# A change to a kernel

A Trainium2 kernel in raw Bass. Each change is traced through the code before it is run; then its result is given, and at the end why.

## The inputs

From the reference program:

~~~python
kernel_name = 'mk_gnn_resnorm_d1_gnn_r32_4e9b6c'
_drawn_inputs = setup_inputs
def setup_inputs(seed: int=0):
    np.random.seed(seed)
    _w = jnp.asarray
    def _rec_inputs():
        import jax
        import jax.numpy as jnp
        _gk = jax.random.key(seed)
        x = -0.000202 + 1 * jax.random.normal(jax.random.fold_in(_gk, 1), (3125, 128), jnp.float32)
        _s = jax.random.randint(jax.random.fold_in(_gk, 2), (25000,), 0, 3125, jnp.int32)
        _d = jax.random.randint(jax.random.fold_in(_gk, 3), (25000,), 0, 3125, jnp.int32)
        _loop = jnp.arange(3125, dtype=jnp.int32)
        src = jnp.concatenate([_s, _d, _loop])
        dst = jnp.concatenate([_d, _s, _loop])
        _o = jnp.argsort(dst, stable=True)
        src = src[_o]
        dst = dst[_o]
        edge_attr_128 = -8.513e-05 + 0.999844 * jax.random.normal(jax.random.fold_in(_gk, 12), (53125, 128), jnp.float32)
        return (x, src, dst, edge_attr_128)
    x, src, dst, edge_attr_128 = _rec_inputs()
    def _L0_gnn_setup():
        import jax, jax.numpy as jnp
        import numpy as np
        N_NODES = 50000
        N_EDGES = 20000
        EMB = 128
        BN_EPS = 1e-05
        key = jax.random.key(seed)
        ks = jax.random.split(key, 8)
        node_feat = jax.random.normal(ks[0], (N_NODES, EMB), dtype=jnp.float32)
        edge_feat = jax.random.normal(ks[1], (N_EDGES, EMB), dtype=jnp.float32)
        src = jax.random.randint(ks[2], (N_EDGES,), 0, N_NODES, dtype=jnp.int64)
        dst = jax.random.randint(ks[3], (N_EDGES,), 0, N_NODES, dtype=jnp.int64)
        eps = jnp.zeros((1,), dtype=jnp.float32)
        W1 = jax.random.normal(ks[4], (EMB, 2 * EMB), dtype=jnp.float32) * (1.0 / np.sqrt(EMB))
        b1 = jnp.zeros((2 * EMB,), dtype=jnp.float32)
        gamma = jnp.ones((2 * EMB,), dtype=jnp.float32)
        beta = jnp.zeros((2 * EMB,), dtype=jnp.float32)
        W2 = jax.random.normal(ks[5], (2 * EMB, EMB), dtype=jnp.float32) * (1.0 / np.sqrt(2 * EMB))
        b2 = jnp.zeros((EMB,), dtype=jnp.float32)
        return {'node_feat': node_feat, 'edge_feat': edge_feat, 'src': src, 'dst': dst, 'eps': eps, 'W1': W1, 'b1': b1, 'gamma': gamma, 'beta': beta, 'W2': W2, 'b2': b2}
    _L0_gnn_all = _L0_gnn_setup()
    _L0_gnn_in = {k: v for k, v in _L0_gnn_all.items() if k in ('eps', 'W1', 'b1', 'gamma', 'beta', 'W2', 'b2')}
    del _L0_gnn_all
    return {'x': x, 'src': src, 'dst': dst, 'edge_attr_128': edge_attr_128, 'L0_gnn_eps': _L0_gnn_in['eps'], 'L0_gnn_W1': _L0_gnn_in['W1'], 'L0_gnn_b1': _L0_gnn_in['b1'], 'L0_gnn_gamma': _L0_gnn_in['gamma'], 'L0_gnn_beta': _L0_gnn_in['beta'], 'L0_gnn_W2': _L0_gnn_in['W2'], 'L0_gnn_b2': _L0_gnn_in['b2']}
def setup_inputs(seed=0):
    import zlib
    import numpy as np
    out = dict(_drawn_inputs(seed))
    spreads = {'L0_gnn_b1': (0.0, 0.1),
     'L0_gnn_gamma': (1.0, 0.2),
     'L0_gnn_beta': (0.0, 0.1),
     'L0_gnn_b2': (0.0, 0.1)}
    factors = {}
    for name, (base, spread) in spreads.items():
        noise = np.random.default_rng([zlib.crc32(name.encode()), seed]).standard_normal(out[name].shape)
        drawn = base * np.exp(spread * noise) if base else spread * noise
        out[name] = jnp.asarray(drawn.astype(out[name].dtype))
    for name, factor in factors.items():
        out[name] = (out[name] * factor).astype(out[name].dtype)
    return out
~~~

## The kernel

This version passes the check below. Parts that the changes do not touch are left out, as marked.

~~~python
from contextlib import ExitStack
import concourse.bass as bass
from concourse import mybir
ALU = mybir.AluOpType
ACT = mybir.ActivationFunctionType
AX_X = mybir.AxisListType.X
F32 = mybir.dt.float32
F16 = mybir.dt.float16
BF16 = mybir.dt.bfloat16
I32 = mybir.dt.int32
U32 = mybir.dt.uint32
P = 128
BANK = 512
LN_EPS = 1e-5
BN_EPS = 1e-5
ROWS = 2
GROUP = P * ROWS
WIN = 20
CHUNK = 3
STEPS_A = 12
ORDER = "CGCGCCGCGCCGCCGG"
LAG = 2
A_C = ORDER.count("C")
A_G = ORDER.count("G")
FILLS = ((3, 6), (6, 9), (9, 12))
B_C = 4
HALF = 4
RING = 4
RING_C = 3
SPARE = 72
PAD = 8192
PARTS = 3
def gnn_layer(nc, x, src, dst, edge, eps, w1, b1, gamma, beta, w2, b2, out):
    N, D = x.shape
    E = src.shape[0]
    H = w1.shape[1]
    HH = H // P
    NT = -(-N // P)
    NL = N - (NT - 1) * P
    NB = -(-N // BANK)
    Q = -(-E // (2 * GROUP))
    QW = 2 * GROUP
    QL = E - (Q - 1) * QW
    G = 2 * Q
    GL = E - (G - 1) * GROUP
    T = G * ROWS
    GC = STEPS_A * A_C
    GF = A_G
    CHUNKS = A_C // CHUNK
    STEP_W = A_C + A_G
    WA = GF
    WB = WA + STEPS_A * STEP_W
    GB = GC + GF + STEPS_A * A_G
    TILES = [-(-NT // (hi - lo)) for lo, hi in FILLS]
    NT_C = max(n * (hi - lo) for n, (lo, hi) in zip(TILES, FILLS))
    STARTS = [0] + [2 * ((lo * A_C * GROUP * N // E - SPARE // 2) // 2) for lo, hi in FILLS]
    CNT = 2 * -(-(-(-(GC - 1) * GROUP * N // E) + SPARE // 2 + WIN) // 2)
    SIZES = [hi - lo for lo, hi in zip(STARTS, STARTS[1:] + [CNT])]
    EARLY = list(range(STARTS[-1] // BANK))
    PLAIN = list(range(-(-CNT // BANK), NB - 1))
    BLOCKS = EARLY + PLAIN + list(range(len(EARLY), PLAIN[0])) + [NB - 1]
    LAST = 3
    KEYS = NT * WIN
    HJ = 2 * ROWS
    assert D == P and H == HH * P and GL > 0 and Q <= P and 4 * Q <= BANK and QW - QL <= GL
    assert A_G < G - GB < 2 * HALF + 2 and KEYS <= BANK and max(SIZES) <= BANK and NT == 4 * (NB - 1) + 1
    assert A_C == CHUNKS * CHUNK and A_C % RING_C == 0 and STEP_W % RING == 0 and HALF < A_G and RING_C < RING
    assert max(TILES) <= STEP_W and FILLS[-1][1] == STEPS_A and NT <= B_C * (G - GB - LAST) + 1
    place_c = [p for p in range(STEP_W) if ORDER[p] == "C"]
    place_g = [p for p in range(STEP_W) if ORDER[p] == "G"]
    def halves(n):
        return (0, HALF), (HALF, n)
    def width(b):
        return min(BANK, N - b * BANK)
    def rows_of(t):
        return NL if t == NT - 1 else P
    x_main = x[0:(NT - 1) * P, :].rearrange("(t p) d -> p t d", p=P)
    out_v = out[0:(NT - 1) * P, :].rearrange("(t p) d -> p t d", p=P)
    with ExitStack() as ctx:
        def sb(name, shape, dt=F32):
            return ctx.enter_context(nc.sbuf_tensor(name, shape, dt))
        def sem(name):
            return ctx.enter_context(nc.semaphore(name))
        big = sb("big", [P, NT_C * CNT // 2])
        at = [0]
        def part(n):
            v = big[:, at[0]:at[0] + n]
            at[0] += n
            assert at[0] <= NT_C * CNT // 2
            return v
        cnt = big[:, :].bitcast(F16).rearrange("p (t n) -> p t n", t=NT_C)
        cnt32 = big[:, :].rearrange("p (t n) -> p t n", t=NT_C)
        hT = part(HH * N).rearrange("p (h n) -> p h n", h=HH)
        oN = part(NT * D).rearrange("p (t d) -> p t d", d=D)
        hit_all = part(NB * BANK).rearrange("p (b n) -> p b n", b=NB)
# ... lines 96 to 100 left out
        T_SET = -(-at[0] // (CNT // 2))
        at[0] = 0
        xN = sb("xN", [P, NT, D])
        xp = sb("xp", [P, NT_C, PARTS, D], BF16)
        aggT = sb("aggT", [P, N + WIN])
        w1_sb = sb("w1_sb", [P, H])
# ... lines 107 to 109 left out
        ones = sb("ones", [P, P])
        zeros = sb("zeros", [P, P])
        diff = sb("diff", [P, P])
        ident = sb("ident", [P, P])
# ... lines 114 to 127 left out
        TESTS = 8 + len(FILLS)
# ... lines 129 to 143 left out
        hit_f = sb("hit_f", [P, A_G, ROWS, WIN])
# ... lines 145 to 162 left out
        ps = ctx.enter_context(nc.psum_tensor("ps", [P, 8, BANK], F32))
        SUMS = RING
# ... lines 165 to 197 left out
        s_hg = sem("s_hg")
# ... lines 199 to 203 left out
        s_ca = sem("s_ca")
        s_agg = sem("s_agg")
        s_blk = sem("s_blk")
        s_ba = sem("s_ba")
# ... lines 208 to 241 left out
        def load_firsts(eng, name, i):
            regs = [eng.alloc_register(f"{name}{n}") for n in range(STEP_W)]
            eng.load(regs, firsts_a[0:1, bass.ds(i * STEP_W, STEP_W)])
            return [nc.snap(r, donate=True, min_val=0, max_val=CNT - WIN if ORDER[(n - LAG) % STEP_W] == "C" else N - 1)
                    for n, r in enumerate(regs)]
        def upper(v):
            return v.bitcast(BF16).rearrange("p (c two) -> p c two", two=2)[:, :, 1]
# ... lines 249 to 256 left out
        def _(sp):
# ... lines 258 to 263 left out
            def chunk(c, a):
                sp.dma_start(ebuf[:, a, :, :], edge_g[:, bass.ds(c * CHUNK, CHUNK), :]).then_inc(s_edge[a], 16)
            def slot(g, k):
                sp.dma_start(egat[:, k, :], edge_g[:, bass.ds(g, 1), :].rearrange("p a c -> p (a c)")
                             ).then_inc(s_eg[k], 16)
# ... lines 269 to 275 left out
                def group(g):
                    sp.dma_start(ebuf[:, 0, 0, :], edge_g[:, g, :]).then_inc(s_ge, 16)
# ... lines 278 to 289 left out
            with sp.Else():
# ... lines 291 to 294 left out
                with sp.Fori(1, STEPS_A) as i:
                    for w in range(STEP_W):
                        if ORDER[w] == "G":
                            k = place_g.index(w)
                            sp.wait_ge(s_win, i * STEP_W + (WA - STEP_W + w + 1))
                            slot(i * A_G + (g0 + k), k)
                        elif place_c.index(w) % CHUNK == CHUNK - 1:
                            a = place_c.index(w) // CHUNK
                            sp.wait_ge(s_win, i * STEP_W + (WA - STEP_W + w + 1))
                            chunk(i * CHUNKS + a, a)
                sp.wait_ge(s_win, WB - STEP_W + place_c[CHUNK - 1] + 1)
                chunk(STEPS_A * CHUNKS, 0)
                for n in range(G - 1 - GB):
                    k = n % A_G
                    sp.wait_ge(s_win, WB - STEP_W + place_g[k] + 1 if n == k else WB + k + 1)
                    slot(GB + n, k)
                k = (G - 1 - GB) % A_G
                sp.wait_ge(s_win, WB + k + 1)
                sp.dma_start(egat[tail_r:tail_r + 1, k, 0:D], tail_1).then_inc(s_tail, 16)
                sp.dma_start(egat[0:tail_r, k, :], tail_v).then_inc(s_tail, 16)
# ... lines 315 to 325 left out
        def _(pool):
            nc.gpsimd.memset(xN[:, NT - 1, :], 0.0).then_inc(s_xz, 1)
            nc.gpsimd.iota(diff[:, :], [[1, P]], base=0, channel_multiplier=-1,
                           allow_small_or_imprecise_dtypes=True).then_inc(s_cst, 1)
            nc.gpsimd.memset(ones[:, :], 1.0).then_inc(s_cst, 1)
            nc.gpsimd.iota(iota_w[:, :, :], [[0, HALF * ROWS], [1, WIN]], base=0, channel_multiplier=0,
                           allow_small_or_imprecise_dtypes=True).then_inc(s_cst, 1)
            nc.gpsimd.iota(iota_k[:, :], [[1, KEYS]], base=0, channel_multiplier=0,
                           allow_small_or_imprecise_dtypes=True).then_inc(s_cst, 1)
            nc.gpsimd.iota(iota_b[:, :], [[1, BANK]], base=0, channel_multiplier=0,
                           allow_small_or_imprecise_dtypes=True).then_inc(s_cst, 1)
            pool.wait_ge(s_flag, 1)
            flag = pool.value_load(wide[0:1, 0:1], min_val=0, max_val=1)
            src_c = srci[:, :, :].rearrange("p q k -> p (q k)")
            def gather(to, ix, op=ALU.bypass):
                pool.sem_inc(s_go, 1)
                return nc.gpsimd.indirect_dma_start(to, None, x[:, :], bass.IndirectOffsetOnAxis(ap=ix, axis=0),
                                                    compute_op=op)
            with pool.If(flag != 0):
                with pool.Fori(0, G) as g:
                    pool.wait_ge(s_gm, g * 2)
                    nc.gpsimd.tensor_copy(idx[:, 0, 0:ROWS], src_c[:, bass.ds(g * ROWS, ROWS)]).then_inc(s_gx, 1)
                    pool.wait_ge(s_gx, g + 1)
                    for j in range(ROWS):
                        gather(grow[:, j, :], idx[:, 0, j:j + 1]).then_inc(s_gg, 16)
                    pool.wait_ge(s_gg, g * 32 + 32)
            with pool.Else():
                def stage(g, a, n, count):
                    nc.gpsimd.tensor_copy(idx[:, a, 0:n * ROWS], src_c[:, bass.ds(g * ROWS, n * ROWS)]).then_inc(s_ix, 1)
                    pool.wait_ge(s_ix, count)
                def rows(a, k, loaded):
                    pool.wait_ge(s_eg[k], loaded)
                    for j in range(ROWS):
                        n = (k - a * HALF) * ROWS + j
                        gather(egat[:, k, j * D:(j + 1) * D], idx[:, a, n:n + 1], ALU.add).then_inc(s_gat[k], 16)
                def landed(k, done):
                    pool.wait_ge(s_gat[k], done * 16 * ROWS)
                for a, (k0, k1) in enumerate(halves(GF)):
                    stage(GC + k0, a, k1 - k0, a + 1)
# ... lines 365 to 388 left out
        def _(act):
# ... lines 390 to 396 left out
            for k, v in enumerate((b1, gamma, beta)):
                act.dma_start(col[:, k, :], v.rearrange("(h p) -> p h", p=P),
                              allow_slow_non_contiguous=True).then_inc(s_w, 16)
            act.wait_ge(s_cst, 2)
            nc.scalar.activation(warm[0:1, 0:1], ones[0:1, 0:1], ACT.Sqrt).then_inc(s_r0, 1)
# ... lines 402 to 405 left out
            act.wait_ge(s_x, 32)
            nc.scalar.activation(xp[:, 0:NT, 0, :], hi_x, ACT.Copy).then_inc(s_xp, 1)
            act.wait_ge(s_e1, 2)
            for b in range(NB):
# ... lines 410 to 412 left out
            act.wait_ge(s_xr, 1)
            nc.scalar.activation(xp[:, 0:NT, 1, :], hi_r, ACT.Copy).then_inc(s_xp, 1)
            act.wait_ge(s_flag, 1)
            flag = act.value_load(wide[0:1, 0:1], min_val=0, max_val=1)
            with act.If(flag == 0):
                def places(c, r, made):
                    for j in range(ROWS):
                        if j == 0:
                            act.wait_ge(s_hl, made)
                        last = nc.scalar.activation(far[:, j, :], iota_k[:, 0:P], ACT.Abs,
                                                    bias=nlo_c[:, bass.ds(c * ROWS + j, 1)])
                    last.then_inc(s_far, 1)
                    act.wait_ge(s_far, made)
                    nc.scalar.activation(hit_l[:, r, :, :], far[:, :, :], ACT.Relu, bias=ones[:, 0:1],
                                         scale=-1.0).then_inc(s_hl, 1)
                def store(i, m, first):
                    act.wait_ge(s_cw, i * A_C + (m + 1 + RING_C))
                    act.wait_ge(s_cc, i * A_C + (m + 1))
                    nc.scalar.activation(cnt[:, 0:NT, bass.ds(first + 1, WIN - 1)],
                                         ps[:, m % RING_C, 0:KEYS].rearrange("p (t n) -> p t n", n=WIN)[:, :, 1:WIN],
                                         ACT.Copy).then_inc(s_cc, 1)
                nlo_c = nlo[:, :, :].rearrange("p q k -> p (q k)")
                act.wait_ge(s_rel, 5)
                for c in range(RING_C - 1):
                    places(c, c, c + 1)
                act.wait_ge(s_fa, STEP_W)
                with act.Fori(0, STEPS_A) as i:
                    firsts = load_firsts(act, "first_act", i)
                    for m in range(A_C):
                        if m >= 1:
                            store(i, m - 1, firsts[place_c[m - 1] + LAG])
                        act.wait_ge(s_cw, i * A_C + (m + RING_C))
                        places(i * A_C + (m + RING_C - 1), (m + RING_C - 1) % RING_C, i * A_C + (m + RING_C))
                    store(i, A_C - 1, firsts[place_c[A_C - 1] + LAG])
            act.wait_ge(s_xp, PARTS)
            for n in range(NB * HH):
                b, h = BLOCKS[n // HH], n % HH
# ... lines 450 to 474 left out
        def _(pe):
            pe.wait_ge(s_cst, 2)
            pe.wait_ge(s_endd, 4)
            nc.tensor.matmul(ps[:, 2, 0:4 * Q], ones[0:Q, :], endd[:, :, :].rearrange("q k r -> q (k r)"),
                             start=True, stop=True).then_inc(s_bc, 1)
            pe.wait_ge(s_id, 1)
            for n, (a, need, count) in enumerate(((srcf, s_src, 1), (dstm, s_q, 2), (keyf, s_q, 3), (lof, s_qs, 3))):
                pe.wait_ge(need, count)
                v = a.rearrange("q (h p j) -> q h j p", h=2, j=ROWS)
                for k in range(HJ):
                    last = nc.tensor.transpose(ps[:, 3 + n, k * Q:(k + 1) * Q], v[:, k // ROWS, k % ROWS, :],
                                               ident[0:Q, 0:Q])
                last.then_inc(s_turn, 1)
            pe.wait_ge(s_w, 112)
            nc.tensor.matmul(ps[:, 7, 0:D + 1], ones[0:1, :], row[0:1, :], start=True, stop=True).then_inc(s_b2e, 1)
            pe.wait_ge(s_x, 32)
            for b in range(NB):
                if b >= 2:
                    pe.wait_ge(s_xs, b - 1)
                for t in range(4 * b, min(4 * b + 4, NT)):
                    r = rows_of(t)
                    k = (t - 4 * b) * P
                    last = nc.tensor.transpose(ps[:, b % 2, k:k + r], xN[0:r, t, :], ident[0:r, 0:r])
                last.then_inc(s_xt, 1)
            pe.wait_ge(s_flag, 1)
            flag = pe.value_load(wide[0:1, 0:1], min_val=0, max_val=1)
# ... lines 501 to 503 left out
            def hidden(n0, n1):
                for n in range(n0, n1):
                    b, h = BLOCKS[n // HH], n % HH
                    pe.wait_ge(s_agg, n // HH + 1)
                    if n >= RING_C:
                        pe.wait_ge(s_hd, n - RING_C + 1)
                    nc.tensor.matmul(ps[:, n % RING_C, 0:width(b)], w1_sb[:, h * P:(h + 1) * P],
                                     aggT[:, b * BANK:b * BANK + width(b)], start=True, stop=True).then_inc(s_h, 1)
            FIRST_H = len(EARLY) * HH
            with pe.If(flag != 0):
                pe.wait_ge(s_cst, 5)
                for b in range(NB):
                    last = nc.tensor.matmul(ps[:, b, :], zeros[:, :], iota_b[:, :], start=True, stop=False,
                                            skip_group_check=True)
                last.then_inc(s_gp, 1)
                with pe.Fori(0, G) as g:
                    for j in range(ROWS):
                        pe.wait_ge(s_gh, g * ROWS + j + 1)
                        for b in range(NB):
                            last = nc.tensor.matmul(ps[:, b, :], msg[:, j, :], hit_all[:, b, :], start=False,
                                                    stop=False, skip_group_check=True)
                        last.then_inc(s_gp, 1)
                for b in range(NB):
                    last = nc.tensor.matmul(ps[:, b, :], zeros[:, :], iota_b[:, :], start=False, stop=True,
                                            skip_group_check=True)
                last.then_inc(s_gp, 1)
                pe.wait_ge(s_agg, NB)
                hidden(0, FIRST_H)
            with pe.Else():
                def edge_parts(v, rows_e, rest, last_part, h, start, stop):
                    for n, e in enumerate((upper(rows_e), upper(rest), last_part)):
                        last = nc.tensor.matmul(v, e, h, start=(start and n == 0), stop=(stop and n == 2))
                    return last
                def gathered(w, bank, k, landed):
                    pe.wait_ge(s_acc, w + 1)
                    pe.wait_ge(s_gat[k], landed)
                    for j in range(ROWS):
                        last = nc.tensor.matmul(ps[:, SUMS + bank, 0:WIN], egat[:, k, j * D:(j + 1) * D],
                                                hit_f[:, k, j, :], start=(j == 0), stop=(j == ROWS - 1))
                    last.then_inc(s_win, 1)
                def multiply(t, f):
                    for n in range(PARTS):
                        nc.tensor.matmul(ps[:, RING_C, 0:SIZES[f]],
                                         xp[:, bass.ds(t, 1), n, :].rearrange("p a d -> p (a d)"),
                                         cnt[:, bass.ds(t, 1), STARTS[f]:STARTS[f] + SIZES[f]].rearrange("p a n -> p (a n)"),
                                         start=False, stop=False, skip_group_check=True)
                def bracket(f, start):
                    return nc.tensor.matmul(ps[:, RING_C, 0:SIZES[f]], zeros[:, :].bitcast(BF16)[:, 0:P],
                                            cnt[:, 0, 0:SIZES[f]], start=start, stop=not start,
                                            skip_group_check=True)
                for k in range(GF):
                    if k % HALF == 0:
                        pe.wait_ge(s_hg, k // HALF + 1)
                    gathered(k, k % RING, k, 16 * ROWS)
                def step_a(i, f=None):
                    for w in range(STEP_W):
                        n = i * STEP_W + (WA + w)
                        bank = (WA + w) % RING
                        if f is not None and w < TILES[f]:
                            multiply(i * TILES[f] + (w - FILLS[f][0] * TILES[f]), f)
                        if ORDER[w] == "G":
                            k = place_g.index(w)
                            if k % HALF == 0:
                                pe.wait_ge(s_hg, i * 2 + (k // HALF + 3))
                            gathered(n, bank, k, i * (16 * ROWS) + 2 * 16 * ROWS)
                            continue
                        m = place_c.index(w)
                        a = m // CHUNK
                        if m % CHUNK == 0:
                            pe.wait_ge(s_hc, i * CHUNKS + (a + 1))
                            pe.wait_ge(s_ec, i * CHUNKS + (a + 1))
                            pe.wait_ge(s_edge[a], i * 16 + 16)
                        pe.wait_ge(s_acc, n + 1)
                        for j in range(ROWS):
                            d = slice(j * D, (j + 1) * D)
                            parts = (upper(ebuf[:, a, m % CHUNK, d]), upper(erest[:, a, m % CHUNK, d]),
                                     elast[:, a, m % CHUNK, d])
                            for q, e in enumerate(parts):
                                last = nc.tensor.matmul(ps[:, SUMS + bank, 0:WIN], e, hit[:, a, (m % CHUNK) * ROWS + j, :],
                                                        start=(j == 0 and q == 0),
                                                        stop=(j == ROWS - 1 and q == PARTS - 1))
                        last.then_inc(s_win, 1)
                        pe.wait_ge(s_hk, i * A_C + (m + 1))
                        pe.wait_ge(s_hl, i * A_C + (m + 2))
                        pe.wait_ge(s_ca, i * A_C + (m + 1))
                        for j in range(ROWS):
                            last = nc.tensor.matmul(ps[:, m % RING_C, 0:KEYS], hit_l[:, m % RING_C, j, :],
                                                    hit_k[:, m % RING_C, j, :], start=(j == 0), stop=(j == ROWS - 1))
                        last.then_inc(s_cw, 1)
                with pe.Fori(0, FILLS[0][0]) as i:
                    step_a(i)
                pe.wait_ge(s_cz, 4)
                pe.wait_ge(s_xp, PARTS)
                for f, (lo, hi) in enumerate(FILLS):
                    pe.wait_ge(s_ca, lo * A_C + RING_C)
                    if f:
                        pe.wait_ge(s_ba, f)
                    bracket(f, True)
                    with pe.Fori(lo, hi) as i:
                        step_a(i, f)
                    bracket(f, False).then_inc(s_blk, 1)
                pe.wait_ge(s_ca, GC + RING_C)
                pe.wait_ge(s_ba, len(FILLS))
                bracket(len(FILLS), True)
                for n in range(G - GB):
                    w = WB + n
                    k = n % A_G
                    for t in range(min(n * B_C, NT), min((n + 1) * B_C, NT)):
                        multiply(t, len(FILLS))
                        if t == NT - 1:
                            bracket(len(FILLS), False).then_inc(s_blk, 1)
                    if n == G - GB - 1:
                        hidden(0, FIRST_H)
                    if k in (0, HALF):
                        pe.wait_ge(s_hg, 2 * STEPS_A + 3 + k // HALF + 2 * (n // A_G))
                    gathered(w, w % RING, k, (2 + STEPS_A + n // A_G) * 16 * ROWS)
            hidden(FIRST_H, NB * HH)
            pe.wait_ge(s_xb, 1)
            for b in range(NB):
                t0, t1 = 4 * b, min(4 * b + 4, NT)
                r = rows_of(t1 - 1)
                if b == 4:
                    pe.wait_ge(s_hd, NB * HH)
                nc.tensor.matmul(ps[0:r, (b + 4) % 8, 0:(t1 - t0) * D], ident[0:r, 0:r],
                                 xN[0:r, t0:t1, :].rearrange("p t d -> p (t d)"), start=True, stop=False,
                                 skip_group_check=True)
            for b in range(NB):
                pe.wait_ge(s_ra, b + 1)
                pe.wait_ge(s_rv, b + 1)
                for t in range(4 * b, min(4 * b + 4, NT)):
                    r = rows_of(t)
                    k = (t - 4 * b) * P
                    for h in range(HH):
                        last = nc.tensor.matmul(ps[0:r, (b + 4) % 8, k:k + D], hT[:, h, t * P:t * P + r], w2_sb[:, h, :],
                                                start=False, stop=(h == HH - 1), skip_group_check=True)
                last.then_inc(s_y, 1)
        @block.vector
        def _(dve):
            nc.vector.memset(srcq[:, :], -1).then_inc(s_pad, 1)
            nc.vector.memset(zeros[:, :], 0.0).then_inc(s_gz, 1)
            dve.wait_ge(s_cst, 1)
            nc.vector.tensor_scalar(ident[:, :], diff[:, :], 0.0, None, ALU.is_equal).then_inc(s_id, 1)
            nc.vector.memset(rel[:, T:T + 2 * HALF], -1.0).then_inc(s_rel, 1)
            nc.vector.memset(epsc[:, 0:1], BN_EPS).then_inc(s_id, 1)
# ... lines 648 to 651 left out
            nc.vector.memset(cnt32[:, NT:NT_C, :], 0.0).then_inc(s_cz, 1)
            nc.vector.memset(xp[:, NT:NT_C, :, :], 0.0).then_inc(s_cz, 1)
            dve.wait_ge(s_idx, 48)
            nc.vector.tensor_copy(dstf, dstq[:, :]).then_inc(s_q, 1)
            dve.wait_ge(s_q, 1)
            dv = dstf.rearrange("q (h c) -> q h c", h=2)
            nc.vector.tensor_reduce(ends[:, 0:2], dv, AX_X, ALU.min).then_inc(s_end, 1)
            nc.vector.tensor_reduce(ends[:, 2:4], dv, AX_X, ALU.max).then_inc(s_end, 1)
            dve.wait_ge(s_end, 2)
            dve.wait_ge(s_id, 4)
# ... lines 662 to 673 left out
            dve.wait_ge(s_low, 5)
            nc.vector.tensor_reduce(most[:, 0:1], gaps[:, 0, :], AX_X, ALU.max).then_inc(s_low, 1)
            nc.vector.tensor_reduce(most[:, 1:2], gaps[:, 0, :], AX_X, ALU.min).then_inc(s_low, 1)
            nc.vector.tensor_reduce(most[:, 2:3], gaps[:, 1, 0:G - 1], AX_X, ALU.min).then_inc(s_low, 1)
            nc.vector.tensor_reduce(most[:, 3:4], gaps[:, 2, 0:G - 1], AX_X, ALU.max).then_inc(s_low, 1)
            dve.wait_ge(s_low, 9)
            end_c = low[:, GC - 1:GC]
            for k, (v, edge_v, op) in enumerate(((most[:, 0:1], WIN, ALU.is_ge), (most[:, 1:2], 1, ALU.is_lt),
# ... lines 682 to 685 left out
                    (low[:, G - LAST:G - LAST + 1], (NB - 1) * BANK, ALU.is_lt),)):
                nc.vector.tensor_scalar(bad[:, k:k + 1], v, float(edge_v), None, op).then_inc(s_bad, 1)
            dve.wait_ge(s_bad, TESTS)
            nc.vector.tensor_reduce(bad[:, TESTS:TESTS + 1], bad[:, 0:TESTS], AX_X, ALU.max).then_inc(s_bad, 1)
            dve.wait_ge(s_bad, TESTS + 1)
            nc.vector.tensor_copy(wide[:, :], bad[:, TESTS:TESTS + 1]).then_inc(s_bad, 1)
# ... lines 692 to 698 left out
            nc.vector.scalar_tensor_tensor(out=dstm, in0=dstm, scalar=float(-PAD), in1=dstf,
                                           op0=ALU.mult, op1=ALU.add).then_inc(s_q, 1)
            nc.vector.tensor_scalar(hiq, srcq[:, :], 7, None, ALU.arith_shift_right).then_inc(s_qs, 1)
            nc.vector.tensor_scalar(loq, srcq[:, :], P - 1, None, ALU.bitwise_and).then_inc(s_qs, 1)
            dve.wait_ge(s_qs, 2)
            dve.wait_ge(s_q, 2)
# ... lines 705 to 725 left out
            dve.wait_ge(s_e1, 1)
            nc.vector.tensor_scalar(b2e[:, D:D + 1], b2e[:, D:D + 1], 1.0, None, ALU.add).then_inc(s_e1, 1)
            dve.wait_ge(s_x, 32)
            nc.vector.tensor_tensor(xr, xN[:, :, :], hi_x, ALU.subtract).then_inc(s_xr, 1)
            dve.wait_ge(s_xr, 1)
            nc.vector.tensor_tensor(xp[:, 0:NT, 2, :], xr, hi_r, ALU.subtract).then_inc(s_xp, 1)
            dve.wait_ge(s_xs, NB)
            dve.wait_ge(s_rel, 5)
            dve.wait_ge(s_cst, 5)
            flag = dve.value_load(wide[0:1, 0:1], min_val=0, max_val=1)
            with dve.If(flag != 0):
                dc = dcol[:, :, :].rearrange("p q k -> p (q k)")
                with dve.Fori(0, G) as g:
                    dve.wait_ge(s_ge, g * 16 + 16)
                    dve.wait_ge(s_gg, g * 32 + 32)
                    for j in range(ROWS):
# ... lines 742 to 747 left out
                        dve.wait_ge(s_gm, g * ROWS + (j + 1))
                        last.then_inc(s_gh, 1)
                dve.wait_ge(s_gp, G * ROWS + 2)
                for b in range(NB):
                    v = aggT[:, b * BANK:b * BANK + width(b)]
                    nc.vector.tensor_tensor(v, v, ps[:, b, 0:width(b)], ALU.add).then_inc(s_agg, 1)
            with dve.Else():
                def hits(g, to, n):
                    r = rel[:, bass.ds(g * ROWS, n * ROWS)]
                    return nc.vector.tensor_tensor(to, iota_w[:, 0:n * ROWS, :],
                                                   r.unsqueeze(2).to_broadcast([P, n * ROWS, WIN]), ALU.is_equal)
                def hits_c(c, a):
                    hits(c * CHUNK, hit[:, a, :, :], CHUNK).then_inc(s_hc, 1)
                def hits_g(g, half, n):
                    k0, k1 = halves(n)[half]
                    hits(g + k0, hit_f[:, k0:k1, :, :].rearrange("p k j n -> p (k j) n"), k1 - k0).then_inc(s_hg, 1)
                def hits_k(c, r):
                    for j in range(ROWS):
                        last = nc.vector.tensor_scalar(hit_k[:, r, j, :], iota_k[:, :], key[:, bass.ds(c * ROWS + j, 1)],
                                                       None, ALU.is_equal)
                    last.then_inc(s_hk, 1)
                def flat(v):
                    return v.rearrange("p k d -> p (k d)")
                def rest_c(a, landed):
                    dve.wait_ge(s_edge[a], landed)
                    e = flat(ebuf[:, a, :, :])
                    nc.vector.tensor_tensor(flat(erest[:, a, :, :]), e, upper(e), ALU.subtract).then_inc(s_er, 1)
                def last_c(a, made):
                    e = flat(erest[:, a, :, :])
                    dve.wait_ge(s_er, made)
                    nc.vector.tensor_tensor(flat(elast[:, a, :, :]), e, upper(e), ALU.subtract).then_inc(s_ec, 1)
                def add_to(first, w, bank):
                    dve.wait_ge(s_win, w + 1)
                    dve.wait_ge(s_acc, w + RING)
                    v = aggT[:, bass.ds(first, WIN)]
                    nc.vector.tensor_tensor(v, v, ps[:, SUMS + bank, 0:WIN], ALU.add).then_inc(s_acc, 1)
                def add_window(w, bank, g):
                    add_to(dve.value_load(lowi[0:1, bass.ds(g, 1)], min_val=0, max_val=N - 1), w, bank)
                def add_first(c, r, first):
                    dve.wait_ge(s_cc, c + 2)
                    v = cnt[:, 0:NT, bass.ds(first, 1)]
                    nc.vector.tensor_tensor(v, v, ps[:, r, 0:KEYS].rearrange("p (t n) -> p t n", n=WIN)[:, :, 0:1],
                                            ALU.add).then_inc(s_ca, 1)
                g0 = GC + GF
                nc.vector.memset(tick[:, 1:2], 0.0).then_inc(s_acc, RING)
                for half in range(2):
                    hits_g(GC, half, GF)
                rows_a = firsts_a[:, :].rearrange("p (i w) -> p i w", w=STEP_W)
                for w in range(STEP_W):
                    if ORDER[w] == "C":
                        m = place_c.index(w)
                        to, of = rows_a[:, 0:STEPS_A, w + LAG], lowi[0:1, 0:GC].rearrange("p (i m) -> p i m", m=A_C)[:, :, m]
                    elif w < STEP_W - LAG:
                        k = place_g.index(w)
                        to, of = rows_a[:, 0:STEPS_A, w + LAG], lowi[0:1, g0:GB].rearrange("p (i k) -> p i k", k=A_G)[:, :, k]
                    else:
                        k = place_g.index(w)
                        to = rows_a[:, :, w + LAG - STEP_W]
                        of = lowi[0:1, GC:GB].rearrange("p (i k) -> p i k", k=A_G)[:, :, k]
                    nc.vector.tensor_copy(to, of).then_inc(s_fa, 1)
                for k in range(HALF):
                    add_window(k, k % RING, GC + k)
                rest_c(0, 16)
                hits_c(0, 0)
                last_c(0, 1)
                hits_g(g0, 0, A_G)
                dve.wait_ge(s_fa, STEP_W)
                nc.vector.memset(tick[:, 3:4], 0.0).then_inc(s_cc, 1)
                nc.vector.memset(tick[:, 0:1], 0.0).then_inc(s_hl, 1)
                for c in range(2):
                    hits_k(c, c)
                dve.wait_ge(s_xp, PARTS)
                nc.vector.memset(cnt32[:, 0:T_SET, 0:1], 0.0).then_inc(s_ca, RING_C)
                nc.vector.memset(cnt32[:, 0:T_SET, (CNT - SPARE) // 2:CNT // 2], 0.0).then_inc(s_cw, RING_C)
                for k in range(HALF, GF - LAG):
                    add_window(k, k % RING, GC + k)
                def add_block(f, done):
                    dve.wait_ge(s_blk, f + 1)
                    dve.wait_ge(s_acc, done)
                    v = aggT[:, STARTS[f]:STARTS[f] + SIZES[f]]
                    nc.vector.tensor_tensor(v, v, ps[:, RING_C, 0:SIZES[f]], ALU.add).then_inc(s_ba, 1)
                def step_a(i, name):
                    firsts = load_firsts(dve, name, i)
                    for w in range(STEP_W):
                        if ORDER[w] == "C":
                            m = place_c.index(w)
                            dve.wait_ge(s_cw, i * A_C + (m + RING_C))
                            hits_k(i * A_C + (m + 2), (m + 2) % RING_C)
                        add_to(firsts[w], i * STEP_W + (WA + w - LAG), (WA + w - LAG) % RING)
                        if w == LAG:
                            hits_g(i * A_G + g0, 1, A_G)
                        if ORDER[w] == "G":
                            k = place_g.index(w)
                            if k == HALF:
                                hits_g(i * A_G + (g0 + A_G), 0, A_G)
                            if w >= STEP_W - LAG:
                                m = A_C + w - STEP_W
                                add_first(i * A_C + m, m % RING_C, firsts[place_c[m] + LAG])
                            continue
                        if m >= LAG:
                            add_first(i * A_C + (m - LAG), (m - LAG) % RING_C, firsts[place_c[m - LAG] + LAG])
                        a = m // CHUNK + 1
                        c = i * CHUNKS + a
                        if m % CHUNK == 0:
                            rest_c(a % CHUNKS, i * 16 + 16 * (1 + a // CHUNKS))
                        if m % CHUNK == 1:
                            last_c(a % CHUNKS, c + 1)
                            hits_c(c, a % CHUNKS)
                steps = [0] + [hi for lo, hi in FILLS]
                for f in range(len(FILLS)):
                    with dve.Fori(steps[f], steps[f + 1]) as i:
                        step_a(i, f"first_dve{f}")
                    add_block(f, steps[f + 1] * STEP_W + WA - LAG + RING)
                hits_g(GB, 1, A_G)
                dve.wait_ge(s_ba, len(FILLS))
                nc.vector.memset(tick[:, 3:4], 0.0).then_inc(s_agg, len(EARLY))
                for w in range(WB - LAG, G):
                    g = GB + w - WB
                    if w == G - LAST:
                        dve.wait_ge(s_acc, w + RING)
                        nc.vector.memset(tick[:, 2:3], 0.0).then_inc(s_agg, len(PLAIN))
                    if w == G - 1:
                        add_block(len(FILLS), w + RING)
                        dve.wait_ge(s_ba, len(FILLS) + 1)
                        nc.vector.memset(tick[:, 0:1], 0.0).then_inc(s_agg, NB - 1 - len(EARLY) - len(PLAIN))
                    add_window(w, w % RING, g)
                    if w == WB + G - GB - A_G - 1:
                        hits(GB + A_G, hit_f[:, 0:G - GB - A_G, :, :].rearrange("p k j n -> p (k j) n"),
                             G - GB - A_G).then_inc(s_hg, 1)
                dve.wait_ge(s_acc, G + RING)
                nc.vector.memset(tick[:, 1:2], 0.0).then_inc(s_agg, 1)
            for n in range(NB * HH):
                b, h = BLOCKS[n // HH], n % HH
                dve.wait_ge(s_hd, n + 1)
                nc.vector.bn_stats(bst[:, h, b, :], hT[:, h, b * BANK:b * BANK + width(b)]).then_inc(s_bst, 1)
            dve.wait_ge(s_bst, NB * HH)
            for h in range(HH):
                nc.vector.bn_aggr(bag[:, h, :], bst[:, h, :, :].rearrange("p b s -> p (b s)")).then_inc(s_bn, 1)
            dve.wait_ge(s_sd, 1)
            nc.vector.reciprocal(rsd[:, :], sd[:, :]).then_inc(s_sc, 1)
            dve.wait_ge(s_sc, 1)
            nc.vector.tensor_tensor(scl[:, :], rsd[:, :], col[:, 1, :], ALU.mult).then_inc(s_sc, 1)
            dve.wait_ge(s_sc, 2)
            nc.vector.tensor_tensor(ms[:, :], bag[:, :, 0], scl[:, :], ALU.mult).then_inc(s_sc, 1)
            dve.wait_ge(s_sc, 3)
            nc.vector.tensor_tensor(sft[:, :], col[:, 2, :], ms[:, :], ALU.subtract).then_inc(s_sc, 1)
            dve.wait_ge(s_sc, 4)
            for b in range(NB):
# ... lines 896 to 900 left out
                dve.wait_ge(s_rt, b + 1)
                nc.vector.tensor_scalar(hb, r, 0.0, None, ALU.max).then_inc(s_rv, 1)
            for b in range(NB + 1):
                if b < NB:
                    t0, t1 = 4 * b, min(4 * b + 4, NT)
                    r = rows_of(t1 - 1)
                    dve.wait_ge(s_y, b + 1)
# ... lines 908 to 921 left out
_INS = ["x", "src", "dst", "edge_attr_128", "L0_gnn_eps", "L0_gnn_W1", "L0_gnn_b1", "L0_gnn_gamma",
        "L0_gnn_beta", "L0_gnn_W2", "L0_gnn_b2"]
def kernel(**inputs):
# ... lines 925 to 930 left out
    for name in _INS:
        a = _np.ascontiguousarray(inputs[name])
        arrays[f"in_{name}_dram"] = a
        args.append(nc.dram_tensor(f"in_{name}_dram", a.shape, _mybir.dt.from_np(a.dtype), kind="ExternalInput").ap())
    out = nc.dram_tensor("out_0_dram", tuple(inputs["x"].shape), _mybir.dt.float32, kind="ExternalOutput").ap()
# ... lines 936 to 939 left out
~~~

## The check

Each version is built for the chip and then run in the instruction-level simulator with its race detector on. The run must end, and the outputs must be finite and agree with the reference within bounds. A version can fail by a data race, a semaphore race, a deadlock, NaN or inf, wrong values, a read of memory that it has not written, or a refusal by the build. The simulator fills memory that was never written with NaN and refuses most reads of bytes that still belong to an earlier tile.

## Change 1, to the kernel above

~~~diff
--- before.py
+++ after.py
@@ -65,7 +65,7 @@
     assert D == P and H == HH * P and GL > 0 and Q <= P and 4 * Q <= BANK and QW - QL <= GL
     assert A_G < G - GB < 2 * HALF + 2 and KEYS <= BANK and max(SIZES) <= BANK and NT == 4 * (NB - 1) + 1
     assert A_C == CHUNKS * CHUNK and A_C % RING_C == 0 and STEP_W % RING == 0 and HALF < A_G and RING_C < RING
-    assert max(TILES) <= STEP_W and FILLS[-1][1] == STEPS_A and NT <= B_C * (G - GB - LAST) + 1
+    assert max(TILES) <= STEP_W and FILLS[-1][1] == STEPS_A and NT <= B_C * (G - GB - 1)
     place_c = [p for p in range(STEP_W) if ORDER[p] == "C"]
     place_g = [p for p in range(STEP_W) if ORDER[p] == "G"]
     def halves(n):
@@ -541,26 +541,32 @@
                         last = nc.tensor.matmul(ps[:, SUMS + bank, 0:WIN], egat[:, k, j * D:(j + 1) * D],
                                                 hit_f[:, k, j, :], start=(j == 0), stop=(j == ROWS - 1))
                     last.then_inc(s_win, 1)
-                def multiply(t, f):
+                def multiply(t, f, first=False, done=False):
                     for n in range(PARTS):
-                        nc.tensor.matmul(ps[:, RING_C, 0:SIZES[f]],
-                                         xp[:, bass.ds(t, 1), n, :].rearrange("p a d -> p (a d)"),
-                                         cnt[:, bass.ds(t, 1), STARTS[f]:STARTS[f] + SIZES[f]].rearrange("p a n -> p (a n)"),
-                                         start=False, stop=False, skip_group_check=True)
-                def bracket(f, start):
-                    return nc.tensor.matmul(ps[:, RING_C, 0:SIZES[f]], zeros[:, :].bitcast(BF16)[:, 0:P],
-                                            cnt[:, 0, 0:SIZES[f]], start=start, stop=not start,
-                                            skip_group_check=True)
+                        last = nc.tensor.matmul(ps[:, RING_C, 0:SIZES[f]],
+                                                xp[:, bass.ds(t, 1), n, :].rearrange("p a d -> p (a d)"),
+                                                cnt[:, bass.ds(t, 1), STARTS[f]:STARTS[f] + SIZES[f]
+                                                    ].rearrange("p a n -> p (a n)"),
+                                                start=(first and n == 0), stop=(done and n == PARTS - 1),
+                                                skip_group_check=True)
+                    if done:
+                        last.then_inc(s_blk, 1)
                 for k in range(GF):
                     if k % HALF == 0:
                         pe.wait_ge(s_hg, k // HALF + 1)
                     gathered(k, k % RING, k, 16 * ROWS)
-                def step_a(i, f=None):
+                def step_a(i, f=None, first=False):
                     for w in range(STEP_W):
                         n = i * STEP_W + (WA + w)
                         bank = (WA + w) % RING
-                        if f is not None and w < TILES[f]:
-                            multiply(i * TILES[f] + (w - FILLS[f][0] * TILES[f]), f)
+                        t = -1 if f is None else w - STEP_W + TILES[f] if first else w
+                        if first and t == 0:
+                            pe.wait_ge(s_ca, i * A_C + RING_C)
+                            if f:
+                                pe.wait_ge(s_ba, f)
+                        if f is not None and 0 <= t < TILES[f]:
+                            multiply(i * TILES[f] + (t - FILLS[f][0] * TILES[f]), f, first and t == 0,
+                                     t == TILES[f] - 1)
                         if ORDER[w] == "G":
                             k = place_g.index(w)
                             if k % HALF == 0:
@@ -595,23 +601,18 @@
                 pe.wait_ge(s_cz, 4)
                 pe.wait_ge(s_xp, PARTS)
                 for f, (lo, hi) in enumerate(FILLS):
-                    pe.wait_ge(s_ca, lo * A_C + RING_C)
-                    if f:
-                        pe.wait_ge(s_ba, f)
-                    bracket(f, True)
-                    with pe.Fori(lo, hi) as i:
+                    step_a(lo, f, True)
+                    with pe.Fori(lo + 1, hi) as i:
                         step_a(i, f)
-                    bracket(f, False).then_inc(s_blk, 1)
-                pe.wait_ge(s_ca, GC + RING_C)
-                pe.wait_ge(s_ba, len(FILLS))
-                bracket(len(FILLS), True)
                 for n in range(G - GB):
                     w = WB + n
                     k = n % A_G
-                    for t in range(min(n * B_C, NT), min((n + 1) * B_C, NT)):
-                        multiply(t, len(FILLS))
-                        if t == NT - 1:
-                            bracket(len(FILLS), False).then_inc(s_blk, 1)
+                    if n == 1:
+                        pe.wait_ge(s_ca, GC + RING_C)
+                        pe.wait_ge(s_ba, len(FILLS))
+                    if n > 0:
+                        for t in range(min((n - 1) * B_C, NT), min(n * B_C, NT)):
+                            multiply(t, len(FILLS), t == 0, t == NT - 1)
                     if n == G - GB - 1:
                         hidden(0, FIRST_H)
                     if k in (0, HALF):
@@ -822,7 +823,7 @@
                 for k in range(HALF, GF - LAG):
                     add_window(k, k % RING, GC + k)
                 def add_block(f, done):
-                    dve.wait_ge(s_blk, f + 1)
+                    dve.wait_ge(s_blk, sum(hi - lo for lo, hi in FILLS[:f + 1]) + f // len(FILLS))
                     dve.wait_ge(s_acc, done)
                     v = aggT[:, STARTS[f]:STARTS[f] + SIZES[f]]
                     nc.vector.tensor_tensor(v, v, ps[:, RING_C, 0:SIZES[f]], ALU.add).then_inc(s_ba, 1)
@@ -858,11 +859,12 @@
                     with dve.Fori(steps[f], steps[f + 1]) as i:
                         step_a(i, f"first_dve{f}")
                     add_block(f, steps[f + 1] * STEP_W + WA - LAG + RING)
-                hits_g(GB, 1, A_G)
                 dve.wait_ge(s_ba, len(FILLS))
                 nc.vector.memset(tick[:, 3:4], 0.0).then_inc(s_agg, len(EARLY))
                 for w in range(WB - LAG, G):
                     g = GB + w - WB
+                    if w == WB:
+                        hits_g(GB, 1, A_G)
                     if w == G - LAST:
                         dve.wait_ge(s_acc, w + RING)
                         nc.vector.memset(tick[:, 2:3], 0.0).then_inc(s_agg, len(PLAIN))
~~~

### Trace

1. The diff, in order.
 - The assert changes from `NT <= B_C * (G - GB - LAST) + 1` to `NT <= B_C * (G - GB - 1)`.
 - `multiply` gains `first` and `done`. It touches PSUM bank 3 (`RING_C`), `xp`, `cnt` and `s_blk`. `bracket` disappears.
 - PE `step_a` gains `first`, a tile index `t`, and waits on `s_ca` and `s_ba`.
 - The fill loop peels step `lo` and loses its brackets. The tail multiplies shift by one `n`.
 - `add_block` waits for a new `s_blk` count.
 - `hits_g(GB, 1, A_G)` (`hit_f`, `s_hg`) moves into the window loop at `w == WB`.

2. Constants. N=3125 and E=53125 give NT=25, NB=7, Q=104, G=208. ORDER has C at 0,2,4,5,7,9,10,12,13 and G at 1,3,6,8,11,14,15, so A_C=9, A_G=7, STEP_W=16. GC=108, WA=7, WB=199, GB=199 and G-GB=9. TILES=[9,9,9] and NT_C=27. STARTS=[0,370,776,1182], CNT=1668, SIZES=[370,406,406,486]. EARLY=[0,1], PLAIN=[4,5], FIRST_H=4. The new assert is 25 <= 32, which holds.

3. Is every tile multiplied exactly once per fill? In the peeled step `t = w - 16 + 9`, so w=7..15 gives t=0..8; the conditional parses as -1, else w-7 if `first`, else w. The index is `i*9 + (t - lo*9)`: step 3 gives tiles 0..8, step 4 gives 9..17 and step 5 gives 18..26. That is 27 tiles. Tiles 25 and 26 are zeroed by `memset(cnt32[:, NT:NT_C, :], 0.0)` and the matching `xp` memset, and PE still executes `pe.wait_ge(s_cz, 4)` first. In the tail, n=1 takes 0..3, n=2 takes 4..7, n=6 takes 20..23 and n=7 takes 24. Complete.

4. Does accumulation start correctly without `bracket(f, True)`? `start=(first and n == 0)` is true only for tile 0, part 0 of each fill, over all 128 partitions and all SIZES[f] columns. The Trainium skill's PSUM page says a start matmul clears the bank's written bits and overwrites; the other matmuls of the fill then find the bits set and add. The old zero product contributed nothing, so the sum is unchanged. The largest width is 486 of 512 columns.

5. Does `stop=(done and n == PARTS - 1)` break the group? `done` is true at t=8 in all three steps, so a stop falls in steps lo and lo+1 while adding continues with start=False. The same page states that the last flag has no observable effect on trn2 and leaves the bits set, and each matmul carries `skip_group_check=True`. The partial sum survives.

6. `s_blk` counts. `if done: last.then_inc(s_blk, 1)` fires once per fill step: 3 by the end of step 5, 6 after step 8, 9 after step 11. In the tail only t=24 fires, giving 10. The DVE waits are `sum(hi - lo for lo, hi in FILLS[:f + 1]) + f // len(FILLS)` = 3, 6, 9 and, with the slice stopping at three entries, 9+1=10. PE is the only printed incrementer, and matmuls finish in order, so each value identifies one matmul. Matched.

7. Can PE write bank 3 while DVE reads it in `add_block`? After the increment at w=8 of step hi-1, the next bank-3 write is step hi at w=7, behind `pe.wait_ge(s_ba, f)`. For the tail it is n=1, behind `pe.wait_ge(s_ba, len(FILLS))`. `s_ba` rises on completion of the DVE add. Windows use banks 4..7 and count products use banks 0..2. No overlap in bank 3.

8. Does the later wait create a cycle? In step 6 PE runs w=0..6 before waiting for s_ba>=1. DVE's `add_block(0)` needs s_blk>=3 (PE step 5, w=8) and s_acc 6*16+7-2+4=105, which its own windows 0..100 supply. PE at w=2 of step 6 has n=105 and needs s_acc>=106, meaning window 101, DVE's first add of step 6, issued after `add_block(0)`. `add_block(0)` needs nothing from PE step 6, so the chain runs forward only. `s_ca >= 6*9+3=57` needs `add_first` through c=53, all issued in DVE steps up to 5. Satisfied without step 6.

9. Are the `cnt` columns complete when read? The wait `i * A_C + RING_C` with i=lo equals the removed `lo * A_C + RING_C`, and it stands before t==0. `add_first` itself waits for `s_cc`, hence for the ACT stores. The tail keeps `GC + RING_C` = 111 at n==1 before any multiply. Columns below STARTS[f+1] are kept away from later groups by the existing tests, part of which are left out. The first fill starts later than before, so it never reads sooner.

10. What did the old `s_blk` order besides bank 3? Its closing bracket followed all of step 11, so after `add_block(2)` DVE knew window 198 was finished. Now 9 is reached at w=8 of step 11, while PE later reads `hit_f` slots 4,5,6 at w=11,14,15 (n=194,197,198). At the old place DVE would have seen only s_win for window 196, leaving slots 5 and 6 open to overwrite. The suspicion is tested against the last hunk: at `w == WB` DVE has executed `add_window(197)` and `add_window(198)`, whose `dve.wait_ge(s_win, w + 1)` demanded 199. PE increments that on the matmul reading slot 6. The hazard is closed by the move.

11. Does the move starve PE? `s_hg` is 2 from GC, 3 from g0, then +2 for each of 12 steps =27. The moved call makes 28 and the call at w=200 makes 29. PE waits: n=0 for 27, n=4 for 28, n=7 for 29. DVE reaches w=199 needing only window 198 and s_acc 202 from its own adds, before n=4 matters. The 29 call overwrites slots 0..1 after `add_window(200)`, that is, after PE's n=0 and n=1 reads. Both wait counts and reuse hold.

12. Tail end. t=24 now finishes at n=7, before gathered window 206. DVE at w=207 waits for s_blk 10 and s_acc 211 (windows 0..206); neither needs n=8. At n=8 PE runs `hidden(0, 4)`, which waits for s_agg 1,1,2,2 (EARLY adds 2) and on ACT through `s_hd`. Then gathered(207) needs s_acc 208, window 203. No circle.

13. `hT` shares `big` with `cnt`. ACT writes hT only after a `hidden` matmul, and the first of those stands at n=8, after the last `cnt` read at n=7; the TensorE page gives matmuls program-order completion. `hidden` writes banks 0..2, whose last DVE reader is covered by s_ca 111 at n==1. The late `add_block` writes aggT from column 1182 while `hidden(0, 4)` reads columns 0..1023. Disjoint.

14. Operands: with `first`, i is a Python integer, and `multiply` already took integers through `bass.ds(t, 1)` in the tail. Dtypes and shapes are unchanged. Lines left out could in principle hold another use of `s_blk`; every printed use is consistent.

15. Weighing. The riskiest consequence is the earlier `s_blk` releasing the `hit_f` slots 4..6 overwrite; `dve.wait_ge(s_win, w + 1)` for window 198 orders it. Counts 3, 6, 9 and 10, the bank-3 handover through `s_ba`, and the `s_hg` sequence 27, 28, 29 all agree. The forecast is a pass, with leftover risk in simulator treatment of mid-accumulation stops and in unseen lines.

Verdict before the run: it passes the check (chance of passing: 90 in 100).

### Result

The version passed the check.

## Why change 1 passed

A near version failed with a data race:

~~~text
RaceCondition: Single-core race (core 0)
WRITE(hit_f) without proper synchronization with prior op READ(hit_f) which is PE instruction #1329, but this WRITE is only synchronized with PE instructions through #1328.
Prior Instruction I-3395 :  PE Matmult wait:S[s_gat5]>=R[PE_tmp_3006] out=[dt.float32@ps_set+2560:[[4096, 128], [1, 20]]] in=[dt.float32@hit_f_set+200:[[280, 128], [1, 20]], dt.float32@egat_set+1280:[[1792, 128], [1, 128]]] start_tensor_calc=True stop_tensor_calc=False tile_size=(128, 128) tile_position=(0, 0) 
[cut]
~~~

From that version to this one:

~~~diff
--- before.py
+++ after.py
@@ -860,9 +860,10 @@
                         step_a(i, f"first_dve{f}")
                     add_block(f, steps[f + 1] * STEP_W + WA - LAG + RING)
-                hits_g(GB, 1, A_G)
                 dve.wait_ge(s_ba, len(FILLS))
                 nc.vector.memset(tick[:, 3:4], 0.0).then_inc(s_agg, len(EARLY))
                 for w in range(WB - LAG, G):
                     g = GB + w - WB
+                    if w == WB:
+                        hits_g(GB, 1, A_G)
                     if w == G - LAST:
                         dve.wait_ge(s_acc, w + RING)
~~~

The riskiest place is the refill of `hit_f` slots 4 to 6 by `hits_g(GB, 1, A_G)`. Before the change, the closing `bracket(f, False).then_inc(s_blk, 1)` followed the whole of step 11, so `add_block(2)` also told DVE that PE had read those slots. Now `s_blk` reaches 9 at `w` = 8 of step 11, while PE reads slots 4, 5 and 6 at `w` = 11, 14 and 15 (windows 194, 197, 198).

The passing version calls `hits_g` at `w == WB`, after `add_window` for windows 197 and 198, whose `dve.wait_ge(s_win, w + 1)` demands 199. PE raises that on the last matmul reading slot 6.

The near version made the call before that loop. There the last `add_to` covers window 196, and `add_first` reaches only the count product after it. Its message fits: the unordered read #1329 waits on `s_gat5`, reads `hit_f_set+200` (5 × 40, slot 5, first row) and writes `ps_set+2560` (bank 5). That is window 197; #1328 is likely that count product.

The deciding rule comes from the message: a write must be ordered after the earlier read. The wait that orders it is in the code.

The trace in hindsight. The forecast was right. Step 10 decided it: it asked what the old `s_blk` count ordered besides bank 3, and found that at the old place slots 5 and 6 were "open to overwrite". The near version's run names the slot 5 read. The pass settles, for the simulator alone, the doubt that step 15 kept about step 5's stops: stops at `t` = 8 in every step of a fill do not spoil the sum there. On the chip, the rule that the last flag has no observable effect comes from the Trainium skill's PSUM page. Step 9 leaned partly on tests that are left out, and step 14 left unseen uses of `s_blk` open; neither showed a fault in this run.

To carry over. When a completion signal is moved earlier in an instruction stream, list every later write that relied on the old, later signal, including writes to buffers it did not name, and find the wait that now orders each one.
